# A change to a kernel

A Trainium2 kernel in raw Bass. Each change is traced through the code before it is run; then its result is given, and at the end why.

## The inputs

From the reference program:

~~~python
kernel_name = 'mk_conv_preact_d4_conv_nhwc128_r2_e324a9'
~~~

The reference program's inputs, by name, type and shape:

~~~text
x: float32 [1, 256, 256, 64]
L0_conv_mask: float32 [1, 256, 256]
L0_conv_norm_w: float32 [64]
L0_conv_norm_b: float32 [64]
L0_conv_w_left: float32 [64, 64]
L0_conv_w_right: float32 [64, 64]
L0_conv_w_lgate: float32 [64, 64]
L0_conv_w_rgate: float32 [64, 64]
L0_conv_w_ogate: float32 [64, 64]
L0_conv_onorm_w: float32 [64]
L0_conv_onorm_b: float32 [64]
L0_conv_w_out: float32 [64, 64]
L1_conv_norm_a: float32 [64]
L1_conv_norm_b: float32 [64]
L1_conv_Wl: float32 [64, 64]
L1_conv_bl: float32 [64]
L1_conv_Wr: float32 [64, 64]
L1_conv_br: float32 [64]
L1_conv_Wlg: float32 [64, 64]
L1_conv_blg: float32 [64]
L1_conv_Wrg: float32 [64, 64]
L1_conv_brg: float32 [64]
L1_conv_Wog: float32 [64, 64]
L1_conv_bog: float32 [64]
L1_conv_on_a: float32 [64]
L1_conv_on_b: float32 [64]
L1_conv_Wo: float32 [64, 64]
L1_conv_bo: float32 [64]
L2_conv_mask: float32 [1, 256, 256]
L2_conv_w_a_p: float32 [64, 64]
L2_conv_b_a_p: float32 [64]
L2_conv_w_a_g: float32 [64, 64]
L2_conv_b_a_g: float32 [64]
L2_conv_w_b_p: float32 [64, 64]
L2_conv_b_b_p: float32 [64]
L2_conv_w_b_g: float32 [64, 64]
L2_conv_b_b_g: float32 [64]
L2_conv_w_g: float32 [64, 64]
L2_conv_b_g: float32 [64]
L2_conv_w_z: float32 [64, 64]
L2_conv_b_z: float32 [64]
L2_conv_ln_in_scale: float32 [64]
L2_conv_ln_in_bias: float32 [64]
L2_conv_ln_out_scale: float32 [64]
L2_conv_ln_out_bias: float32 [64]
L3_conv_ln_in_g: float32 [64]
L3_conv_ln_in_b: float32 [64]
L3_conv_ln_out_g: float32 [64]
L3_conv_ln_out_b: float32 [64]
L3_conv_Wl: float32 [64, 64]
L3_conv_bl: float32 [64]
L3_conv_Wr: float32 [64, 64]
L3_conv_br: float32 [64]
L3_conv_Wo: float32 [64, 64]
L3_conv_bo: float32 [64]
L3_conv_Wlg: float32 [64, 64]
L3_conv_blg: float32 [64]
L3_conv_Wrg: float32 [64, 64]
L3_conv_brg: float32 [64]
L3_conv_Wog: float32 [64, 64]
L3_conv_bog: float32 [64]
~~~

## The kernel

This version passes the check below. Parts that the changes do not touch are left out, as marked.

~~~python
from contextlib import ExitStack
import concourse.bass as bass
from concourse import mybir
F32 = mybir.dt.float32
BF16 = mybir.dt.bfloat16
F16 = mybir.dt.float16
ALU = mybir.AluOpType
ACT = mybir.ActivationFunctionType
P = 128
N = 256
C = 64
HALF = 32
NT = N // P
BLK = 16
COLS = 2048
NCH = N * N // 2 // COLS
# ... lines 17 to 20 left out
TOKENS = N * N // 2
W_SCALE = 1024.0
CREDIT = 64
LAYERS = [
    dict(k_is_b=True, masked=True, low=True, left_a=True, gate_first=True, div=1.0),
    dict(k_is_b=False, masked=False, low=False, left_a=False, gate_first=True, div=float(N)),
    dict(k_is_b=True, masked=True, low=False, left_a=True, gate_first=False, div=1.0),
    dict(k_is_b=False, masked=False, low=False, left_a=True, gate_first=False, div=1.0),
# ... lines 29 to 49 left out
def build(nc, x_in, masks, consts, params, out):
    ctx = ExitStack()
    with ctx:
# ... lines 53 to 61 left out
        XHA = nc.dram_tensor("XHA", [4, C, NT, N // 2, P], F16).ap()
        OS = nc.dram_tensor("OS", [NT, N // 16, P, 2, 256], F32).ap()
        LR = sb("LR", [P, NT, C, N])
        LRb = LR[:, :, :, :].rearrange("p t c m -> p (t c m)").bitcast(BF16)[:, 0:NT * C * N] \
            .rearrange("p (t c m) -> p t c m", t=NT, c=C)
        flat = LR[:, :, :, :].rearrange("p t c m -> p (t c m)")
        class Arena:
            def __init__(self, at=0):
                self.at = at
            def take(self, cols):
                v = flat[:, self.at:self.at + cols]
                self.at += cols
                assert self.at <= NT * C * N
                return v
        kept0 = sb("kept0", [P, HALF * N])
# ... lines 77 to 79 left out
        squares = [sb(f"squares{i}", [P, 4 * N]) for i in range(2)]
        rings = [[sb(f"{name}s", [P, 2 * BANK])[:, :], square[:, :]] for name, square in zip(("sig", "msg"), squares)]
        sig, msg = ([v[:, i * 256:(i + 1) * 256].rearrange("p (c m) -> p c m", c=C) for v in ring for i in range(4)]
                    for ring in rings)
        sum1 = sb("sum1", [P, NT, 2 * N])
        sum2 = sb("sum2", [P, NT, 2 * N])
        mask_sb = sb("mask_sb", [P, NT, N])
# ... lines 87 to 94 left out
        squares_out = sb("squares_out", [P, COLS], BF16)
# ... lines 96 to 111 left out
        prep = sem("prep")
# ... lines 113 to 136 left out
        squares_ready = sem("squares_ready")
        summed = sem("summed")
        sums_cleared = sem("sums_cleared")
# ... lines 140 to 156 left out
        def advance(*counts):
            for sem_, n in counts:
                sem_.n += n
# ... lines 160 to 162 left out
        def load_parameters(sp, number):
            sp.dma_start(prms[number % 2][:, :], params[number]).then_inc(prep.s, 16)
            if LAYERS[number]["masked"]:
                sp.dma_start(mask_sb[:, :, :], masks[number // 2]).then_inc(prep.s, 16)
# ... lines 167 to 213 left out
        def fold(number):
            prm, vec, wog, unscale = prms[number % 2], vector_of(number), wogs[number % 2], unscales[number % 2]
            whigh, wlow = halves_of_w[number % 2]
            wout_c, bias_c, late = wout_cs[number % 2], bias_cs[number % 2], not LAYERS[number]["gate_first"]
# ... lines 218 to 266 left out
            def row(dve):
                if late:
                    dve.wait_ge(late_folded.s, late_folded.n + 1)
                    dve.tensor_copy(wout_c[:, :], centered_w).then_inc(late_folded.s, 1)
                    dve.tensor_tensor(bias_c, biased_w, vec(V_BO), ALU.add).then_inc(late_folded.s, 1)
# ... lines 272 to 294 left out
        def advance_fold(number):
            advance((weights, 16), (folded, 5))
            if not LAYERS[number]["gate_first"]:
                advance((folded, 1), (late_folded, 3))
# ... lines 299 to 312 left out
        with nc.Block() as block:
# ... lines 314 to 320 left out
            def _(act):
                act.dma_start(kst[:, :], consts).then_inc(prep.s, 16)
# ... lines 323 to 329 left out
        with nc.Block() as block:
            @block.sync
            def _(sp):
# ... lines 333 to 337 left out
                for h in range(2):
                    sp.wait_ge(enter_paired.s, enter_paired.n + NCH - 3 + h)
                    load_xt_chunk(sp, h, h, LAYERS[0]["k_is_b"])
            @block.tensor
            def _(pe):
# ... lines 343 to 351 left out
                pe.wait_ge(prep.s, prep.n + 48)
# ... lines 353 to 379 left out
            def _(dve):
# ... lines 381 to 391 left out
                def prepare_weights(t):
                    if t == 8:
                        dve.wait_ge(prep.s, prep.n + 48)
# ... lines 395 to 406 left out
        advance((prep, 48))
        advance_fold(0)
        advance(*((landed[h], 4 * NCH) for h in range(4)), (stored[0], 4 * NCH), (stored[1], 4 * NCH),
                (enter_paired, NCH), (enter_turned, 4 * NCH), (enter_copied, 4 * NCH), (enter_counted, 4 * NCH))
        def prepare(number, layer):
            mean, var = small[:, 0:1], small[:, 1:2]
            dev, second, logarithm, a, b, cb = (small[:, i:i + 1] for i in range(2, 8))
            from_sums, sum_of_x = number > 0, LAYERS[number - 1]["gate_first"]
            total, squared_total = small[:, 8:9], small[:, 9:10]
            with nc.Block() as block:
# ... lines 417 to 432 left out
                def _(dve):
                    if from_sums:
# ... lines 435 to 439 left out
                        if sum_of_x:
                            dve.tensor_scalar(mean, total, 1.0 / TOKENS, None, ALU.mult).then_inc(step.s, 1)
                            dve.tensor_scalar(dev, total, 1.0 / TOKENS, shift, ALU.mult, ALU.add) \
# ... lines 443 to 450 left out
                        dve.scalar_tensor_tensor(var, squared_total, 1.0 / TOKENS, second, ALU.mult, ALU.add) \
# ... lines 452 to 458 left out
                    dve.scalar_tensor_tensor(second, dev, dev, var, ALU.mult, ALU.add).then_inc(step.s, 1)
# ... lines 460 to 465 left out
            advance((step, 11))
            if from_sums:
                advance((summed_up, 5))
        def norm(block, number, layer):
            ar = Arena(6 * COLS)
            xa = xt_chunks
            high, low = ([ar.take(COLS // 2).bitcast(F16), v[:, :, :].rearrange("p t n -> p (t n)").bitcast(F16)]
                         for v in (sum1, sum2))
# ... lines 474 to 562 left out
            def _(dve):
                def scale(t):
                    dve.wait_ge(rooted.s, rooted.n + t + 1)
                    dve.wait_ge(lows_ready.s, lows_ready.n + t - 3)
                    dve.scalar_tensor_tensor(yc[t % 4], banks[t % 3][:, :], cb, rs[t % 3], ALU.add, ALU.mult).then_inc(normed.s, 1)
                def halve(t):
# ... lines 569 to 574 left out
                    dve.tensor_scalar(to, y, X_SCALE, None, ALU.add).then_inc(highs_ready.s, 1)
                    dve.wait_ge(highs_ready.s, highs_ready.n + t + 1)
                    dve.scalar_tensor_tensor(rest, y, X_SCALE, to, ALU.add, ALU.subtract).then_inc(lows_ready.s, 1)
# ... lines 578 to 584 left out
            advance(*((loaded[h], 32 * len(range(h, from_dram, 3))) for h in range(3)), (stored[2], 16 * (NCH - from_dram)), (stored[0], per * NCH // 2), (stored[1], per * NCH // 2),
# ... lines 586 to 588 left out
        def project(block, number, layer, half):
            k_is_b, masked = layer["k_is_b"], layer["masked"]
# ... lines 591 to 594 left out
            each = 2 if masked else 1
# ... lines 596 to 602 left out
            def _(sp):
                if half == 1:
                    sp.wait_ge(stored[1].s, stored[1].n)
                    sp.wait_ge(summed.s, summed.n)
# ... lines 607 to 618 left out
            def _(pe):
# ... lines 620 to 632 left out
                with pe.Fori(0, NCH // 4) as i:
                    for h in range(4):
                        pe.wait_ge(landed[h].s, landed[h].n + 32 * i + 32)
                        if masked:
# ... lines 637 to 645 left out
                        for two in range(2):
                            for q in (2 * two, 2 * two + 1):
# ... lines 648 to 652 left out
                            for q in (2 * two, 2 * two + 1):
# ... lines 654 to 660 left out
            def _(act):
                if half == 0:
                    act.preload_act_table_set("sigmoid_and_others")
                if masked:
                    with act.Fori(0, NCH // 4) as i:
                        for h in range(4):
                            for g in range(8):
                                group = 32 * i + 8 * h + g
                                act.wait_ge(projected.s, projected.n + group + 1)
                                if half == 1 and g >= 4:
                                    act.wait_ge(summed.s, summed.n)
# ... lines 672 to 677 left out
                else:
                    with act.Fori(0, NCH // 4) as i:
                        for h in range(4):
                            for q in range(4):
                                unit = 16 * i + 4 * h + q
                                act.wait_ge(projected.s, projected.n + unit + 1)
                                if half == 1 and q >= 2:
                                    act.wait_ge(summed.s, summed.n)
# ... lines 686 to 688 left out
            if masked:
                @block.gpsimd
                def _(pool):
                    with pool.Fori(0, NCH // 4) as i:
                        for h in range(4):
                            for g in by_pool:
# ... lines 695 to 697 left out
                                if half == 1 and g >= 4:
                                    pool.wait_ge(summed.s, summed.n)
# ... lines 700 to 704 left out
            def _(dve):
# ... lines 706 to 709 left out
                if masked:
# ... lines 711 to 741 left out
            advance(*((landed[h], 8 * NCH) for h in range(4)), (projected, 4 * each * NCH), (gates_ready, 4 * each * NCH),
                    (products_ready, 4 * each * NCH))
            if masked:
                advance((gates_masked, 6 * NCH), (gate_masked_v, 2 * NCH))
# ... lines 746 to 750 left out
        class Homes:
            def __init__(self, number):
                layer = LAYERS[number]
                low, end, gate_first = layer["low"], number == len(LAYERS) - 1, layer["gate_first"]
# ... lines 755 to 765 left out
        def kept(half, ut, low):
            if low:
                v = flat[:, (8 + 2 * ut) * COLS:(10 + 2 * ut) * COLS] if half == 0 else kept0[:, ut * 4096:(ut + 1) * 4096]
                return v.bitcast(BF16).rearrange("p (c j) -> p c j", j=N)
            return (kept0[:, :] if ut == 0 else flat[:, 0:HALF * N]).rearrange("p (c j) -> p c j", j=N)
# ... lines 771 to 792 left out
        def contract(block, number, layer):
# ... lines 794 to 798 left out
            more = number + 1 < len(LAYERS)
# ... lines 800 to 803 left out
            def _(pe):
                pe.wait_ge(products_ready.s, products_ready.n)
                for e, (piece, g) in enumerate(parts):
# ... lines 807 to 815 left out
                    for c in range(4):
                        ch = 16 * cq + 4 * g + c
                        for kt in range(NT):
                            last = pe.matmul(banks[e % 3][:, c * N:(c + 1) * N],
                                             src[:, kt, off_a + ch, ut * P:(ut + 1) * P],
                                             src[:, kt, off_b + ch, :], start=kt == 0, stop=kt == NT - 1)
                    last.then_inc(contracted.s, 1)
            @block.scalar
            def _(act):
                for e, (piece, g) in enumerate(parts):
                    if more and e == 6:
                        fold_act(act)
                    if piece >= 2 and g == 0:
                        act.wait_ge(stored[piece % 2].s, stored[piece % 2].n + 16)
                        act.wait_ge(summed.s, summed.n + 4 * 4 * (piece - 1))
                    act.wait_ge(contracted.s, contracted.n + e + 1)
                    act.activation(by_channel[piece % 2][:, 4 * g:4 * g + 4, :, :],
                                   banks[e % 3][:, :].rearrange("p (c v r) -> p c v r", c=4, r=16),
                                   ACT.Copy).then_inc(copied.s, 1)
                    act.wait_ge(copied.s, copied.n + e + 1)
                    if e >= 2:
                        act.wait_ge(summed.s, summed.n + 4 * (e - 1))
                    act.activation(squares[e % 2][:, :].rearrange("p (c v r) -> p c v r", c=4, r=16),
                                   by_channel[piece % 2][:, 4 * g:4 * g + 4, :, :],
                                   ACT.Square).then_inc(squares_ready.s, 1)
            @block.vector
            def _(dve):
                dve.wait_ge(stored[1].s, stored[1].n)
                dve.memset(sum1[:, :, :], 0.0).then_inc(sums_cleared.s, 1)
                dve.memset(sum2[:, :, :], 0.0).then_inc(sums_cleared.s, 1)
                dve.wait_ge(sums_cleared.s, sums_cleared.n + 2)
                if more:
                    dve.wait_ge(prep.s, prep.n + (32 if LAYERS[number + 1]["masked"] else 16))
                for e, (piece, g) in enumerate(parts):
                    ut = piece // 2
                    if more and e == 1:
                        fold_start(dve)
                    if more and e == 4:
                        fold_copy(dve)
                    if more and e == 6:
                        fold_greatest(dve)
                    if more and e == 8:
                        fold_row(dve)
                    if more and e == 10:
                        fold_rest(dve)
                    for two in range(2):
                        if two == 0:
                            dve.wait_ge(copied.s, copied.n + e + 1)
                        if e or two:
                            dve.wait_ge(summed.s, summed.n + 4 * e + 2 * two - 1)
                        dve.tensor_tensor(sum1[:, ut, :].rearrange("p (c v r) -> p c v r", c=2, r=16),
                                          sum1[:, ut, :].rearrange("p (c v r) -> p c v r", c=2, r=16),
                                          by_channel[piece % 2][:, 4 * g + 2 * two:4 * g + 2 * two + 2, :, :],
                                          ALU.add).then_inc(summed.s, 1)
                        if two == 0:
                            dve.wait_ge(squares_ready.s, squares_ready.n + e + 1)
                        if e or two:
                            dve.wait_ge(summed.s, summed.n + 4 * e + 2 * two)
                        dve.tensor_tensor(sum2[:, ut, :], sum2[:, ut, :],
                                          squares[e % 2][:, 2 * two * N:2 * (two + 1) * N],
                                          ALU.add).then_inc(summed.s, 1)
            @block.sync
            def _(sp):
                if more:
                    load_parameters(sp, number + 1)
                for piece in range(4):
                    ut, cq = divmod(piece, 2)
                    if piece == 3:
                        sp.wait_ge(stored[0].s, stored[0].n + 32)
                        sp.wait_ge(summed.s, summed.n + 4 * 4 * 3)
                        for h in range(2):
                            load_xh_chunk(sp, h, h, layer["k_is_b"])
                    sp.wait_ge(copied.s, copied.n + 4 * (piece + 1))
                    sp.dma_start(OS[ut, :, :, cq, :].rearrange("v p f -> p v f"),
                                 hold[piece % 2].rearrange("p (v f) -> p v f", v=16)) \
                        .then_inc(stored[piece % 2].s, 16)
                sp.wait_ge(stored[0].s, stored[0].n + 32)
            advance((contracted, 16), (copied, 16), (squares_ready, 16), (summed, 64), (stored[0], 32), (stored[1], 32),
                    (sums_cleared, 2))
            if more:
                advance((prep, 32 if LAYERS[number + 1]["masked"] else 16))
# ... lines 897 to 902 stand in the diff
                fold_project, fold_turn, fold_spread, fold_act, fold_start, fold_copy, fold_greatest, fold_row, fold_rest = \
                    fold(number + 1)
            def result(e):
                ut, g = parts[e]
                return keep[ut][:, 4 * g:4 * g + 4, :]
            def by_channels(v):
                return v.rearrange("p (c j) -> p c j", j=N)
            @block.tensor
            def _(pe):
                def sum_channels(e):
                    ut, g = parts[e]
                    if e % 2 == 0:
                        pe.wait_ge(copied.s, copied.n + e // 2 + 1)
                    else:
                        pe.wait_ge(copied_v.s, copied_v.n + e // 2 + 1)
                    for two in range(2):
                        last = pe.matmul(by_channels(bank(4 + ut)), ident_low[:, :], result(e)[:, 2 * two:2 * two + 2, :],
                                         start=(g, two) == (0, 0), stop=(g, two) == (7, 1))
                    last.then_inc(channel_sums.s, 1)
                pe.wait_ge(products_ready.s, products_ready.n)
                for e, (ut, g) in enumerate(parts):
                    if half == 0 and e == 4:
                        fold_project(pe)
                    if half == 0 and e == 7:
                        fold_turn(pe)
                    if half == 0 and e == 9:
                        fold_spread(pe)
                    if e >= 2 and e % 2 == 0:
                        pe.wait_ge(copied.s, copied.n + e // 2)
                    elif e >= 2:
                        pe.wait_ge(copied_v.s, copied_v.n + e // 2)
                    for c in range(4):
                        for kt in range(NT):
                            last = pe.matmul(banks[e % 2][:, c * N:(c + 1) * N],
                                             LRb[:, kt, 4 * g + c, ut * P:(ut + 1) * P],
                                             LRb[:, kt, HALF + 4 * g + c, :], start=kt == 0, stop=kt == NT - 1)
                    last.then_inc(contracted.s, 1)
                    if e >= 1:
                        sum_channels(e - 1)
                sum_channels(15)
            @block.scalar
            def _(act):
                act.preload_act_table_set("natural_log_exp_and_others")
                for e, (ut, g) in enumerate(parts):
                    if half == 0 and e == 6:
                        fold_act(act)
                    if half == 1 and e == 11:
                        root(act, 0)
                        act.preload_act_table_set("sigmoid_and_others")
                    if e % 2 == 0:
                        act.wait_ge(contracted.s, contracted.n + e + 1)
                        act.activation(result(e), by_channels(banks[0][:, :]), ACT.Copy).then_inc(copied.s, 1)
                        act.wait_ge(copied.s, copied.n + e // 2 + 1)
# ... lines 956 to 962 stand in the diff
                def copy(e):
                    dve.wait_ge(contracted.s, contracted.n + e + 1)
                    dve.tensor_copy(result(e), by_channels(banks[1][:, :])).then_inc(copied_v.s, 1)
# ... lines 966 to 977 stand in the diff
                        dve.tensor_copy(sum1[:, ut, :], bank(4 + ut)).then_inc(sums_taken.s, 1)
                    else:
                        dve.tensor_tensor(sum1[:, ut, :], bank(4 + ut), sum1[:, ut, :], ALU.add) \
# ... lines 981 to 988 stand in the diff
                for e in range(17):
                    if half == 0 and e == 1:
                        fold_start(dve)
                    if half == 0 and e == 4:
                        fold_copy(dve)
                    if half == 0 and e == 6:
                        fold_greatest(dve)
                    if half == 0 and e == 8:
                        fold_row(dve)
                    if half == 0 and e == 10:
                        fold_rest(dve)
                    if e % 2:
# ... lines 1001 to 1010 stand in the diff
                        dve.wait_ge(moment.s, moment.n + 3)
                        normalize_chunk(dve, layer, homes, 0)
                    if half == 1 and e == 13:
                        dve.wait_ge(mean_off.s, mean_off.n + 2)
                        dve.wait_ge(moment.s, moment.n + 8)
# ... lines 1016 to 1021 stand in the diff
                    load_parameters(sp, number + 1)
                    sp.wait_ge(contracted.s, contracted.n + 1)
                    for h in range(4):
                        load_xh_chunk(sp, h, h, layer["k_is_b"])
                else:
                    sp.wait_ge(contracted.s, contracted.n + 8)
                    load_xh(sp, layer, homes, 0)
                    load_xt(sp, homes, 0)
                    load_xt(sp, homes, 1)
                    sp.wait_ge(contracted.s, contracted.n + 16)
                    for c in range(1, len(homes.xh)):
                        load_xh(sp, layer, homes, c)
# ... lines 1034 to 1042 stand in the diff
            off_a, off_b = (0, HALF) if layer["left_a"] else (HALF, 0)
            keep = [kept(1, ut, False) for ut in range(2)]
            parts = [(ut, g) for ut in range(2) for g in range(8)]
            @block.tensor
            def _(pe):
                pe.wait_ge(products_ready.s, products_ready.n)
                for e, (ut, g) in enumerate(parts):
                    if e >= 3:
                        pe.wait_ge(copied.s, copied.n + e - 2)
                    for c in range(4):
                        for kt in range(NT):
                            last = pe.matmul(banks[e % 3][:, c * N:(c + 1) * N],
                                             src[:, kt, off_a + 4 * g + c, ut * P:(ut + 1) * P],
                                             src[:, kt, off_b + 4 * g + c, :], start=kt == 0, stop=kt == NT - 1)
                    last.then_inc(contracted.s, 1)
            @block.scalar
            def _(act):
                act.preload_act_table_set("natural_log_exp_and_others")
                for e, (ut, g) in enumerate(parts):
                    if e == 11:
                        root(act, 0)
                        act.preload_act_table_set("sigmoid_and_others")
                    act.wait_ge(contracted.s, contracted.n + (e + 1 if ut == 0 else e // 2 * 2 + 2))
                    act.activation(keep[ut][:, 4 * g:4 * g + 4, :], banks[e % 3][:, :].rearrange("p (c j) -> p c j", c=4),
                                   ACT.Copy).then_inc(copied.s, 1)
                    act.wait_ge(copied.s, copied.n + e + 1)
                    if e >= 2:
                        act.wait_ge(summed.s, summed.n + 4 * (e - 1))
                    act.activation(squares[e % 2][:, :].rearrange("p (c j) -> p c j", c=4),
                                   keep[ut][:, 4 * g:4 * g + 4, :], ACT.Square).then_inc(squares_ready.s, 1)
            @block.vector
            def _(dve):
                dve.memset(epso[:, :], EPS * layer["div"] ** 2)
                for e, (ut, g) in enumerate(parts):
                    if e == 9:
                        dve.wait_ge(summed.s, summed.n + 36)
                        moments(dve, 0)
                    if e == 12:
                        dve.wait_ge(moment.s, moment.n + (3 if layer["gate_first"] else 8))
                        normalize_chunk(dve, layer, homes, 0)
                    if e == 13 and layer["gate_first"]:
                        dve.wait_ge(mean_off.s, mean_off.n + 2)
                        dve.wait_ge(moment.s, moment.n + 8)
                        v = wide(homes.nrm[0])
                        dve.tensor_tensor(v, v, token(sum2, 0, C), ALU.mult).then_inc(normalized.s, 1)
                    for two in range(2):
                        if two == 0:
                            dve.wait_ge(copied.s, copied.n + e + 1)
                        if e or two:
                            dve.wait_ge(summed.s, summed.n + 4 * e + 2 * two - 1)
                        dve.tensor_tensor(sum1[:, ut, :].rearrange("p (c j) -> p c j", c=2),
                                          sum1[:, ut, :].rearrange("p (c j) -> p c j", c=2),
                                          keep[ut][:, 4 * g + 2 * two:4 * g + 2 * two + 2, :],
                                          ALU.add).then_inc(summed.s, 1)
                        if two == 0:
                            dve.wait_ge(squares_ready.s, squares_ready.n + e + 1)
                        if e or two:
                            dve.wait_ge(summed.s, summed.n + 4 * e + 2 * two)
                        dve.tensor_tensor(sum2[:, ut, :], sum2[:, ut, :],
                                          squares[e % 2][:, 2 * two * N:2 * (two + 1) * N],
                                          ALU.add).then_inc(summed.s, 1)
            @block.sync
            def _(sp):
                for h in range(2):
                    sp.wait_ge(stored[h].s, stored[h].n)
                sp.wait_ge(contracted.s, contracted.n + 10)
                load_os(sp, layer, homes, 0)
                load_os(sp, layer, homes, 1)
                load_xh(sp, layer, homes, 0)
                load_xt(sp, homes, 0)
                sp.wait_ge(contracted.s, contracted.n + 12)
                load_xh(sp, layer, homes, 1)
                load_xt(sp, homes, 1)
                sp.wait_ge(contracted.s, contracted.n + 14)
                load_os(sp, layer, homes, 2)
                load_os(sp, layer, homes, 3)
                if len(homes.xt) > 2:
                    load_xt(sp, homes, 2)
                sp.wait_ge(contracted.s, contracted.n + 16)
                for c in range(2, len(homes.xh)):
# ... lines 1123 to 1125 left out
            advance((contracted, 16), (copied, 16), (squares_ready, 16), (summed, 64))
        def moments_on_gpsimd(pool):
            s1, t1, s2 = sum1[:, 1, 0:N], sum1[:, 1, N:2 * N], sum2[:, 1, 0:N]
            n = moment.n + 8
            pool.wait_ge(summed.s, summed.n)
            pool.wait_ge(sums_taken.s, sums_taken.n)
            pool.tensor_tensor(s1, s1, t1, ALU.add).then_inc(moment.s, 1)
            pool.tensor_tensor(s2, s2, sum2[:, 1, N:2 * N], ALU.add).then_inc(moment.s, 1)
# ... lines 1134 to 1143 left out
        def moments(dve, ut):
            s1, t1, s2 = sum1[:, ut, 0:N], sum1[:, ut, N:2 * N], sum2[:, ut, 0:N]
            n = moment.n + 8 * ut
            dve.tensor_tensor(s1, s1, t1, ALU.add).then_inc(moment.s, 1)
            dve.tensor_tensor(s2, s2, sum2[:, ut, N:2 * N], ALU.add).then_inc(moment.s, 1)
# ... lines 1149 to 1156 left out
        def root(act, ut, made=6):
            s2, log = sum2[:, ut, 0:N], sum2[:, ut, N:2 * N]
# ... lines 1159 to 1163 left out
        def token(t, c, channels):
            ut, vb = at(c)
            v = t[:, ut, 0:N].rearrange("p (s v) -> p s v", s=2)[:, :, 16 * vb:16 * vb + 16]
# ... lines 1167 to 1169 left out
        def normalize_chunk(dve, layer, homes, c):
            ut, vb = at(c)
            by, op, done = (sum1, ALU.subtract, mean_off) if layer["gate_first"] else (sum2, ALU.mult, normalized)
# ... lines 1173 to 1181 left out
        def finish(block, number, layer):
            low, gate_first, end, homes = layer["low"], layer["gate_first"], number == len(LAYERS) - 1, Homes(number)
# ... lines 1184 to 1202 left out
            def _(sp):
# ... lines 1204 to 1231 left out
                if not end:
# ... lines 1233 to 1235 left out
                    for h in range(2):
                        load_xt_chunk(sp, h, h, LAYERS[number + 1]["k_is_b"])
# ... lines 1238 to 1289 left out
            def _(act):
# ... lines 1291 to 1310 left out
                def square(t):
                    c, q = divmod(t, 4)
                    if c == NCH - 1:
                        act.wait_ge(x_ready.s, x_ready.n + t + 1)
                        act.wait_ge(stats_taken.s, stats_taken.n + c + q)
                        act.activation(pair_cols(squares_out[:, :], q), pair_cols(x_of(c), q), ACT.Square, bias=shift,
                                       accum_out=stats[:, c + q, 1:2]).then_inc(stats_taken.s, 1)
                    elif q == 3:
                        act.wait_ge(x_ready.s, x_ready.n + t + 1)
                        act.wait_ge(stats_taken.s, stats_taken.n + c)
                        act.activation(squares_out[:, :], x_of(c), ACT.Square, bias=shift,
                                       accum_out=stats[:, c, 1:2]).then_inc(stats_taken.s, 1)
                def second_root(t):
# ... lines 1324 to 1327 left out
                    if t == 2:
                        act.wait_ge(summed.s, summed.n)
# ... lines 1330 to 1334 left out
            def _(pool):
                def normalize(k):
# ... lines 1337 to 1340 left out
                    pool.tensor_tensor(v, v, token(sum2, c, C), ALU.mult).then_inc(normalized.s, 1)
                def add(t):
# ... lines 1343 to 1348 left out
                    pool.tensor_tensor(by_b(x_of(c), q) if end else by_token_cols(x_of(c), q),
                                       by_token(gated[t % 4]), by_token_cols(xi[c % len(xi)], q),
                                       ALU.add).then_inc(x_ready.s, 1)
# ... lines 1352 to 1356 left out
                else:
                    unrolled(tiles, (second_moments, 0), (add, 0))
            @block.vector
            def _(dve):
# ... lines 1361 to 1376 left out
                def add(t):
# ... lines 1378 to 1381 left out
                    dve.scalar_tensor_tensor(pair_cols(x_of(c), q), tall(bank(4 + t % 2)), vec(V_BO),
                                             pair_cols(x_of(c), q), ALU.add, ALU.add,
                                             accum_out=stats[:, t, 0:1]).then_inc(x_ready.s, 1)
                def gate_late(t):
# ... lines 1386 to 1388 left out
                    dve.scalar_tensor_tensor(gated[t % 4], bank(4 + t % 2), bias_c, og[t % 4],
                                             ALU.add, ALU.mult,
                                             accum_out=None if end else stats[:, t, 0:1]).then_inc(gated_ready.s, 1)
                dve.wait_ge(summed.s, summed.n)
                if gate_first:
                    unrolled(tiles, (gate, GL), (add, AL), (normalize, 0))
                else:
                    unrolled(tiles, (normalize, 0), (gate_late, GL))
            for h in range(4):
                advance((landed[h], 0 if low else 4 * NCH), (loaded_xh[h], 8 * NCH), (loaded_xt[h], 4 * NCH),
                        (stored[h], 4 * NCH))
            advance((turned, 4 * NCH), (gate_projected, 4 * NCH), (out_projected, 4 * NCH), (scaled, 4 * NCH),
                    (gate_ready, 4 * NCH), (gated_ready, 4 * NCH), (x_ready, 4 * NCH), (moment, 8 + MOMENTS),
                    (normalized, NCH if gate_first else 2 * NCH))
            if gate_first:
                advance((mean_off, 2 * NCH))
            if end:
                advance((turned_back, 4 * NCH), (tokens_ready, 4 * NCH))
            else:
                advance((stats_taken, NCH + 3))
        for number, layer in enumerate(LAYERS):
# ... lines 1410 to 1460 left out
def kernel(**inputs):
# ... lines 1462 to 1482 left out
    masks = np.stack([np.ascontiguousarray(m[0].T.reshape(NT, P, N).transpose(1, 0, 2))
# ... lines 1484 to 1490 left out
~~~

## The check

Each version is built for the chip and then run in the instruction-level simulator with its race detector on. The run must end, and the outputs must be finite and agree with the reference within bounds. A version can fail by a data race, a semaphore race, a deadlock, NaN or inf, wrong values, a read of memory that it has not written, or a refusal by the build. The simulator fills memory that was never written with NaN and refuses most reads of bytes that still belong to an earlier tile.

## Change 1, to the kernel above

~~~diff
--- before.py
+++ after.py
@@ -897,6 +897,7 @@
                 advance_fold(number + 1)
         def contract_low(block, number, layer, half):
             homes = Homes(number)
+            summing = [sum2[:, :, :].rearrange("p t n -> p (t n)"), squares_out[:, :].bitcast(F32)]
             keep = [kept(half, ut, True) for ut in range(2)]
             parts = [(ut, g) for ut in range(2) for g in range(8)]
             if half == 0:
@@ -956,7 +957,7 @@
                     else:
                         act.wait_ge(copied_v.s, copied_v.n + e // 2 + 1)
                     if e >= 2:
-                        act.wait_ge(summed.s, summed.n + 2 * (e - 1))
+                        act.wait_ge(summed.s, summed.n + (e - 1) + (1 if half == 1 and e >= 10 else 0))
                     act.activation(by_channels(squares[e % 2][:, :]), result(e), ACT.Square).then_inc(squares_ready.s, 1)
             @block.vector
             def _(dve):
@@ -966,12 +967,13 @@
                 def add_squares(e):
                     ut = parts[e][0]
                     dve.wait_ge(squares_ready.s, squares_ready.n + e + 1)
-                    for two in range(2):
-                        if e or two:
-                            dve.wait_ge(summed.s, summed.n + 2 * e + two)
-                        dve.tensor_tensor(sum2[:, ut, :], sum2[:, ut, :],
-                                          squares[e % 2][:, 2 * two * N:2 * (two + 1) * N],
-                                          ALU.add).then_inc(summed.s, 1)
+                    if e:
+                        dve.wait_ge(summed.s, summed.n + e + (1 if half == 1 and e > 8 else 0))
+                    dve.tensor_tensor(summing[ut], summing[ut], squares[e % 2][:, :], ALU.add).then_inc(summed.s, 1)
+                def pair_up(ut):
+                    dve.wait_ge(summed.s, summed.n + 9 * ut + 8)
+                    dve.tensor_tensor(sum2[:, ut, :], summing[ut][:, 0:2 * N], summing[ut][:, 2 * N:4 * N],
+                                      ALU.add).then_inc(summed.s, 1)
                 def take_sums(ut):
                     dve.wait_ge(channel_sums.s, channel_sums.n + 8 * ut + 8)
                     if half == 0:
@@ -981,8 +983,9 @@
                             .then_inc(sums_taken.s, 1)
                 if half == 0:
                     dve.wait_ge(stored[1].s, stored[1].n)
-                    dve.memset(sum2[:, :, :], 0.0).then_inc(sums_cleared.s, 1)
-                    dve.wait_ge(sums_cleared.s, sums_cleared.n + 1)
+                    for ut in range(2):
+                        dve.memset(summing[ut], 0.0).then_inc(sums_cleared.s, 1)
+                    dve.wait_ge(sums_cleared.s, sums_cleared.n + 2)
                     dve.wait_ge(prep.s, prep.n + (32 if LAYERS[number + 1]["masked"] else 16))
                 else:
                     dve.memset(epso[:, :], EPS * layer["div"] ** 2)
@@ -1001,10 +1004,12 @@
                         copy(e)
                     if e > 0:
                         add_squares(e - 1)
+                    if half == 1 and e == 8:
+                        pair_up(0)
                     if e == 9:
                         take_sums(0)
                         if half == 1:
-                            dve.wait_ge(summed.s, summed.n + 18)
+                            dve.wait_ge(summed.s, summed.n + 9)
                             dve.wait_ge(sums_taken.s, sums_taken.n + 1)
                             moments(dve, 0)
                     if half == 1 and e == 12:
@@ -1016,6 +1021,8 @@
                         v = wide(homes.nrm[0])
                         dve.tensor_tensor(v, v, token(sum2, 0, C), ALU.mult).then_inc(normalized.s, 1)
                 take_sums(1)
+                if half == 1:
+                    pair_up(1)
             @block.sync
             def _(sp):
                 if half == 0:
@@ -1034,9 +1041,9 @@
                     for c in range(2, len(homes.xt)):
                         load_xt(sp, homes, c)
             advance((contracted, 16), (copied, 8), (copied_v, 8), (channel_sums, 16), (sums_taken, 2),
-                    (squares_ready, 16), (summed, 32))
+                    (squares_ready, 16), (summed, 16 if half == 0 else 18))
             if half == 0:
-                advance((sums_cleared, 1), (prep, 32 if LAYERS[number + 1]["masked"] else 16))
+                advance((sums_cleared, 2), (prep, 32 if LAYERS[number + 1]["masked"] else 16))
                 advance_fold(number + 1)
         def contract_kept(block, number, layer):
             homes, src = Homes(number), LR
~~~

### Trace

1. Hunks in order.
- Hunk 1 adds `summing`: entry 0 is `sum2` flattened, [128, 1024] fp32; entry 1 is `squares_out` viewed as fp32.
- Hunk 2 changes the ScalarE wait on `summed` before a `squares[e % 2]` write.
- Hunk 3 makes `add_squares` one 1024-wide add with one increment, and adds `pair_up`.
- Hunk 4 clears both `summing` entries, with two increments of `sums_cleared`.
- Hunk 5 calls `pair_up(0)` at e == 8 in half 1 and changes the wait before `moments` from 18 to 9.
- Hunk 6 calls `pair_up(1)` after `take_sums(1)` in half 1.
- Hunk 7 advances `summed` by 16 or 18 and `sums_cleared` by 2.

2. Shapes. `sum2` is [P, 2, 512], so entry 0 has 1024 columns. `squares_out` is [P, 2048] BF16, or 4096 bytes per partition, so entry 1 also has 1024 fp32 columns. `squares[i]` is [P, 4 * N] = 1024. Every operand of the add matches in shape, all are in SBUF, and all start at partition 0. The Trainium skill wants the start of an fp32 operand on a multiple of 4 bytes; the allocation base of `squares_out` is not printed, though a 4096-byte row gives no sign of an odd base. A view of BF16 as a wider type appears nowhere else in the printed lines, which leaves a small build risk.

3. Does the sum mean the same? Before, each pair of channels was added to 512 columns. Now column c*256+j collects channel position c for token j, over eight groups per half. `pair_up` adds columns 0:512 to 512:1024, giving the former [c mod 2, j] layout. `moments` then adds columns N:2N to 0:N. The total covers the same squares in another order of addition, and stays in fp32. The values agree.

4. DVE counts in half 0, relative to `summed.n`. add_squares(0) has no wait and makes 1. add_squares(1) waits 1 and makes 2. add_squares(8) waits 8, add_squares(15) waits 15 and makes 16. The advance is 16, which agrees.

5. DVE counts in half 1. Adds 0 to 7 make 8. At e == 8 the loop runs add_squares(7), then pair_up(0), which waits 9*0+8 = 8 and makes 9. At e == 9 add_squares(8) waits 8 + 0 and makes 10. Is it wrong that this add does not wait for pair_up(0)? It touches `squares_out` and `squares[0]`, while pair_up(0) touches only `sum2`, so nothing is shared. add_squares(9) waits 9+1 = 10, which covers add 8, the earlier writer of `summing[1]`. add_squares(15) waits 16 and makes 17. pair_up(1) waits 9+8 = 17 and makes 18. The advance is 18.

6. Can different increments meet the wait of 9 before `moments(dve, 0)`? All increments of `summed` here come from DVE; the Trainium skill describes its queue as strict FIFO. The ninth is pair_up(0), so its write of `sum2[:, 0, :]` has completed when `moments` reads it. The wait is tight and names the proper producer.

7. ScalarE rewrites `squares[e % 2]` at e, which needs add e-2 complete. Half 0: add k completes at k+1, so e-1 is needed and written. Half 1: for e = 9, add 7 completes at 8, wait 8. For e = 10, add 8 completes at 10, and the wait is 9+1 = 10. For e = 15, add 13 completes at 15, wait 14+1 = 15. No early overwrite is possible. Is there a cycle? The square at e = 10 needs pair_up(0) and add 8, and these need only squares 0 to 8, already produced. DVE also issues copy(9) before add 8, and PE's contraction 9 waits for the copy of 7, issued long before. The chain moves forward.

8. Overlap inside `sum2`. In half 1 pair_up(0) reads `sum2[:, 1, :]` as in1 and writes `sum2[:, 0, :]` over in0 with an identical pattern. A two-source add has no 2-port mode and the overlap is exact, so each element is read before it is written. The stale columns in `sum2[:, 1, :]` are then overwritten in full by pair_up(1), which reads only `squares_out`. Between those, `moments(dve, 0)`, `root(act, 0)` and the chunk-0 normalizing touch ut = 0, whose bytes pair_up(1) does not touch.

9. Initialization. Half 0 clears `summing[0]` and `summing[1]`, each increments `sums_cleared`, and the wait is for 2. Both writes precede the first add. The memset of `sum2` keeps the former `stored[1]` guard and extent. For `squares_out`, the printed writers are the ScalarE squares of `finish`. The printed LAYERS entries give `low=True` to layer 0 only, so no `finish` precedes this clear, and `prepare` is a Block of its own before it. The left-out lines of entry, `norm` and `fold` could name `squares_out`; they cannot be judged.

10. Survival between halves. `sum2` already had to live through `project` for half 1. `squares_out` must now do so too. The printed lines of `project` name rings made from `squares` and separate `sigs`/`msgs` buffers, not `squares_out`. The ring reuse waits `summed.s, summed.n`; after the advance of 16 this means add 15 of half 0 has finished reading `squares[1]`. The smaller advance therefore still closes that reuse.

11. Phases share a `block` argument, so no barrier should be assumed before `finish`. Could ScalarE's `act.activation(squares_out[:, :], ...)` overwrite the bytes while pair_up(1) reads? That square first waits `x_ready.n + t + 1`. For a gate_first layer `x_ready` is raised by DVE `add`, after DVE's `dve.wait_ge(summed.s, summed.n)`. With the advance of 18 this wait includes pair_up(1). The chain pair_up(1), DVE wait, add, `x_ready`, ScalarE square is complete.

12. Readers of `sum2[:, 1, :]` afterwards: `moments_on_gpsimd` waits `summed.n`, now including 18, and `sums_taken.n`. `second_root` also waits `summed.n`. Neither can read before pair_up(1) lands. `take_sums(1)` touches `sum1` and a bank, so the position of pair_up(1) after it is harmless.

13. Weighing. Counts, shapes, ring reuse and both reductions agree on first, middle and last trips. The riskiest new access is the partial sum of ut = 1 living in `squares_out` until pair_up(1), against the later squares; it is closed by ScalarE's wait on `x_ready`, which is raised by a DVE `add` issued after pair_up(1). What remains open is a hidden use of `squares_out` between the halves and the widening view. The forecast is that the version passes.

Verdict before the run: it passes the check (chance of passing: 87 in 100).

### Result

The version passed the check. It also gave the right result on a Trainium2 chip.

## Why change 1 passed

A near version failed with a data race:

~~~text
RaceCondition: Single-core race (core 0)
WRITE(squares0) without proper synchronization with prior op READ(squares0) which is DVE instruction #585, but this WRITE is only synchronized with DVE instructions through #584.
Prior Instruction I-5675 : DVE TensorTensor wait:S[summed]>=88 out=[dt.float32@squares_out_set:[[1024, 128], [1, 1024]]] in=[dt.float32@squares_out_set:[[1024, 128], [1, 1024]], dt.float32@squares0_set:[[1024, 128], [1, 1024]]] op=AluOpType.add  update:S[summed]++1
[cut]
~~~

From that version to this one:

~~~diff
--- before.py
+++ after.py
@@ -958,5 +958,5 @@
                         act.wait_ge(copied_v.s, copied_v.n + e // 2 + 1)
                     if e >= 2:
-                        act.wait_ge(summed.s, summed.n + (e - 1) + (1 if half == 1 and e > 10 else 0))
+                        act.wait_ge(summed.s, summed.n + (e - 1) + (1 if half == 1 and e >= 10 else 0))
                     act.activation(by_channels(squares[e % 2][:, :]), result(e), ACT.Square).then_inc(squares_ready.s, 1)
             @block.vector
~~~

The place most easily broken is ScalarE's reuse of `squares[0]` at e = 10 in half 1. The rule comes from the code: the square at e must wait until add e-2 has finished reading the buffer. Each add now increments `summed` once, but `pair_up(0)` inserts another increment after add 7. Relative to the half's base, add 7 makes 8, `pair_up(0)` makes 9 and add 8 makes 10. The square at e = 10 therefore needs 10, and the passing line asks for 9 + 1 = 10 through `e >= 10`.

The near version had `e > 10`, so it waited for 9, which `pair_up(0)` already gives. The message shows the result: a write of `squares0` not ordered after a DVE add that reads `squares0` and accumulates into `squares_out`, with wait `summed` >= 88. That operand means ut = 1 and the even buffer. The two versions differ only in the wait at e = 10 of half 1, so the pair is add 8 and the square at e = 10. The wait of 88 is then a base of 80 plus 8; the base cannot be recounted from the printed lines. The instruction it is synchronized through, #584, is likely copy(9), which ScalarE had already awaited on `copied_v`. Half 0 has no `pair_up`, so 9 suffices there.

The trace in hindsight. The forecast was right. Step 7 decided it: "For e = 10, add 8 completes at 10, and the wait is 9+1 = 10", the exact count the near version missed. No count in the trace is false. One statement in step 10 is: the printed lines of `project` do not name the rings or the `sigs`/`msgs` buffers, which are printed only where `build` allocates them. Step 9 leaned on the printed `LAYERS` entries when it wrote "so no `finish` precedes this clear". Step 8 placed chunk 0 in ut = 0 without the body of `at`, and step 10 could not see all of `project`. The pass settles the doubt about the build accepting `squares_out[:, :].bitcast(F32)`, and shows no harmful use of `squares_out` between the halves on the run made. The run on the chip gave the right result too.

To carry over. When an extra increment is inserted in the middle of a counted stream, recount every wait that crosses it, and test the first trip whose awaited operation follows the insertion, here add 8 awaited by the square at e = 10.
